# Bank assignment of the placement tiles in PSUM, their reuse waits, and the bank budget around them

A Trainium2 kernel in raw Bass, reviewed for correctness before it was run.

## The reference

~~~python
import numpy as np
import jax
import jax.numpy as jnp
def _softmax(x, axis=-1):
    return jax.nn.softmax(x, axis=axis)
def _gelu(x):
    return jax.nn.gelu(x, approximate=True)
def _silu(x):
    return jax.nn.silu(x)
def _sigmoid(x):
    return jax.nn.sigmoid(x)
def _layernorm(x, axis=-1, eps=1e-05):
    m = jnp.mean(x, axis=axis, keepdims=True)
    v = jnp.var(x, axis=axis, keepdims=True)
    return (x - m) / jnp.sqrt(v + eps)
def _scatter_add(tgt, idx, src, axis=0):
    return tgt.at[idx].add(src)
def _segment_sum(src, seg, n):
    return jax.ops.segment_sum(src, seg, n)
kernel_name = 'mk_gnn_preln_d1_gnn_r8_4d08a3'
def setup_inputs(seed: int=0):
    np.random.seed(seed)
    _w = jnp.asarray
    def _rec_inputs():
        import jax
        import jax.numpy as jnp
        _gk = jax.random.key(seed)
        x = -0.000202 + 1 * jax.random.normal(jax.random.fold_in(_gk, 1), (12500, 64), jnp.float32)
        src = jax.random.randint(jax.random.fold_in(_gk, 2), (400000,), 0, 12500, jnp.int32)
        dst = jax.random.randint(jax.random.fold_in(_gk, 3), (400000,), 0, 12500, jnp.int32)
        _o = jnp.argsort(dst, stable=True)
        src = src[_o]
        dst = dst[_o]
        edge_attr_32 = -5.16925e-05 + 1.00005 * jax.random.normal(jax.random.fold_in(_gk, 12), (400000, 32), jnp.float32)
        return (x, src, dst, edge_attr_32)
    x, src, dst, edge_attr_32 = _rec_inputs()
    def _L0_gnn_setup():
        import jax, jax.numpy as jnp
        import numpy as np
        N_NODES = 12500
        N_EDGES = 400000
        EDGE_OUT = 32
        HID = 128
        NODE_OUT = 64
        N_GRAPHS = 16
        key = jax.random.key(seed)
        ks = jax.random.split(key, 9)
        x = jax.random.normal(ks[0], (N_NODES, 64), dtype=jnp.float32)
        edge_index = jax.random.randint(ks[1], (2, N_EDGES), 0, N_NODES, dtype=jnp.int64)
        edge_attr = jax.random.normal(ks[2], (N_EDGES, EDGE_OUT), dtype=jnp.float32)
        u = jax.random.normal(ks[3], (N_GRAPHS, 1), dtype=jnp.float32)
        batch = jnp.sort(jax.random.randint(ks[4], (N_NODES,), 0, N_GRAPHS, dtype=jnp.int64))
        d_in = 3 * EDGE_OUT + 1
        W1 = jax.random.normal(ks[5], (d_in, HID), dtype=jnp.float32) / np.sqrt(d_in)
        b1 = jnp.zeros((HID,), dtype=jnp.float32)
        W2 = jax.random.normal(ks[6], (HID, NODE_OUT), dtype=jnp.float32) / np.sqrt(HID)
        b2 = jnp.zeros((NODE_OUT,), dtype=jnp.float32)
        return {'x': x, 'edge_index': edge_index, 'edge_attr': edge_attr, 'u': u, 'batch': batch, 'W1': W1, 'b1': b1, 'W2': W2, 'b2': b2}
    _L0_gnn_all = _L0_gnn_setup()
    _L0_gnn_in = {k: v for k, v in _L0_gnn_all.items() if k in ('u', 'W1', 'b1', 'W2', 'b2')}
    del _L0_gnn_all
    return {'x': x, 'src': src, 'dst': dst, 'edge_attr_32': edge_attr_32, 'L0_gnn_u': _L0_gnn_in['u'], 'L0_gnn_W1': _L0_gnn_in['W1'], 'L0_gnn_b1': _L0_gnn_in['b1'], 'L0_gnn_W2': _L0_gnn_in['W2'], 'L0_gnn_b2': _L0_gnn_in['b2']}
def reference(x, src, dst, edge_attr_32, L0_gnn_u, L0_gnn_W1, L0_gnn_b1, L0_gnn_W2, L0_gnn_b2):
    import jax
    import jax.numpy as jnp
    def _L0_gnn_ref(x, edge_index, edge_attr, u, batch, W1, b1, W2, b2):
        import jax, jax.numpy as jnp
        import numpy as np
        N_NODES = 12500
        N_EDGES = 400000
        EDGE_OUT = 32
        HID = 128
        NODE_OUT = 64
        N_GRAPHS = 16
        N = x.shape[0]
        row = edge_index[0]
        seg_sum = jax.ops.segment_sum(edge_attr, row, num_segments=N)
        seg_max = jax.ops.segment_max(edge_attr, row, num_segments=N)
        cnt = jax.ops.segment_sum(jnp.ones((edge_attr.shape[0], 1), edge_attr.dtype), row, num_segments=N)
        seg_mean = seg_sum / jnp.maximum(cnt, 1.0)
        seg_max = jnp.where(cnt > 0, seg_max, 0.0)
        h = jnp.concatenate([seg_sum, seg_max, seg_mean, u[batch]], axis=1)
        h = jax.nn.relu(h @ W1 + b1)
        return h @ W2 + b2
    edge_index = jnp.stack([src, dst])
    batch0 = jnp.zeros((12500,), jnp.int32)
    h = jnp.maximum(_layernorm(x, axis=-1), 0.0)
    x = x + _L0_gnn_ref(h, edge_index, edge_attr_32, L0_gnn_u, batch0, L0_gnn_W1, L0_gnn_b1, L0_gnn_W2, L0_gnn_b2)
    return x
_drawn_inputs = setup_inputs
def setup_inputs(seed=0):
    import zlib
    import numpy as np
    out = dict(_drawn_inputs(seed))
    spreads = {'L0_gnn_b1': (0.0, 0.289), 'L0_gnn_b2': (0.0, 0.1)}
    factors = {'L0_gnn_u': 3.002}
    for name, (base, spread) in spreads.items():
        noise = np.random.default_rng([zlib.crc32(name.encode()), seed]).standard_normal(out[name].shape)
        drawn = base * np.exp(spread * noise) if base else spread * noise
        out[name] = jnp.asarray(drawn.astype(out[name].dtype))
    for name, factor in factors.items():
        out[name] = (out[name] * factor).astype(out[name].dtype)
    return out
~~~

## The kernel before

This version failed with a data race:

~~~text
PsumBankConflict: PSUM bank conflict (core 0): DVE READ(place_ps) and the earlier PE WRITE(place_ps) both use PSUM bank 4, partitions 0-31, and nothing orders them: the earlier instruction is PE instruction #3163 and engine DVE is only synchronized with PE instructions through #3160. Two engines may not access one 2048-byte PSUM bank within the same 32-partition quadrant at the same time, reads included and whether or not their bytes overlap (here partitions 0-127 on PE and 0-127 on DVE): the bank is one single-ported RAM per partition and the hardware does not arbitrate. On trn2 the NEFF runs to completion and NRT reports TRAINIUM_NC_ERROR_TYPE_PSUM_COLLISION (NRT_EXEC_COMPLETED_WITH_ERR, code 1004), a colliding read can return corrupted data and a colliding Activation or DVE write is mostly dropped; measured for every pairing of a PE write, an Activation read or write and a DVE read or write in one block, clean across quadrants and across banks. Order the two with a semaphore wait, or put them on different banks. (neuron-cc's scheduler fences such pairs, in a pass concourse does not run; Tile serializes the accesses to each PSUM bank.)
Prior Instruction I-400 :  PE Matmult out=[dt.float32@place_ps_set+128:[[1024, 128], [1, 128]]] in=[dt.bfloat16@hot_owner_set+128:[[3200, 128], [1, 128]], dt.bfloat16@earlier_set+128:[[3200, 128], [1, 128]]] start_tensor_calc=False stop_tensor_calc=True tile_size=(128, 128) tile_position=(0, 0)  update:S[place_ready]++1
[cut]
~~~

~~~python
from contextlib import ExitStack
import numpy as np
import concourse.bass as bass
from concourse import mybir
FP32 = mybir.dt.float32
BF16 = mybir.dt.bfloat16
I32 = mybir.dt.int32
ALU = mybir.AluOpType
ACT = mybir.ActivationFunctionType
AXIS_X = mybir.AxisListType.X
FLT_MAX = float(np.finfo(np.float32).max)
def build(nc, x, src, edge_attr, u, w1, b1, w2, b2, out, rows):
    P = 128
    EDGES, FEAT = edge_attr.shape
    NODES, NODE_OUT = x.shape
    HID = w1.shape[1]
    BLOCKS = -(-NODES // P)
    TILES = EDGES // P
    GROUP = 5
    GROUPS = 5
    CHUNK = GROUP * GROUPS
    CHUNKS = TILES // CHUNK
    assert EDGES == P * CHUNK * CHUNKS
    WINDOW = 64
    SLOTS = 7
    ROUNDS = BLOCKS // SLOTS
    assert ROUNDS * SLOTS == BLOCKS
    CAT = 3 * FEAT
    FULL_P = NODES // BLOCKS
    REST = NODES - FULL_P * BLOCKS
    BANK_COLS = 512
    src_view = src.rearrange("(p t) -> p t", p=P)
    edge_view = edge_attr.rearrange("(p t) f -> p (t f)", p=P)
    ctx = ExitStack()
    with ctx:
        def sb(name, shape, dt):
            return ctx.enter_context(nc.sbuf_tensor(name, shape, dt))
        def ps(name, shape, dt):
            return ctx.enter_context(nc.psum_tensor(name, shape, dt))
        def sem(name):
            return ctx.enter_context(nc.semaphore(name))
        iota_i = sb("iota_i", [P, P], I32)
        iota_b = sb("iota_b", [P, P], BF16)
        iota_f = sb("iota_f", [P, WINDOW], FP32)
        before_f = sb("before_f", [P, P], FP32)
        before_b = sb("before_b", [P, P], BF16)
        ident_f = sb("ident_f", [P, P], FP32)
        ident_b = sb("ident_b", [P, P], BF16)
        zeros_b = sb("zeros_b", [P, P], BF16)
        zeros_f = sb("zeros_f", [P, P], FP32)
        src_i = sb("src_i", [P, TILES], I32)
        run_sum = sb("run_sum", [P, BLOCKS, FEAT], FP32)
        run_max = sb("run_max", [P, BLOCKS, FEAT], FP32)
        owner = run_sum[:, :, :].rearrange("p b f -> p (b f)")[:, 0:TILES]
        block_of = run_max[:, :, :].rearrange("p b f -> p (b f)")[:, 0:TILES]
        owner_c = sb("owner_c", [P, CHUNK], FP32)
        block_c = sb("block_c", [P, CHUNK], FP32)
        hot_block = sb("hot_block", [P, CHUNK, BLOCKS], BF16)
        hot_owner = sb("hot_owner", [P, CHUNK, P], BF16)
        hot_block_t = sb("hot_block_t", [BLOCKS, GROUPS, GROUP * P], BF16)
        hot_block_tf = sb("hot_block_tf", [BLOCKS, GROUPS, GROUP * P], FP32)
        earlier = sb("earlier", [P, GROUPS, GROUP * P], BF16)
        start_sb = sb("start_sb", [BLOCKS, GROUP, P], FP32)
        picked = sb("picked", [P, P], BF16)
        position_f = sb("position_f", [P, CHUNK], FP32)
        position = sb("position", [P, CHUNK], I32)
        edges = sb("edges", [P, GROUPS, GROUP * FEAT], FP32)
        count = sb("count", [BLOCKS, P], FP32)
        cumul = sb("cumul", [BLOCKS, P], FP32)
        block_base = sb("block_base", [BLOCKS, 1], FP32)
        offset = sb("offset", [BLOCKS, P], FP32)
        count_t = sb("count_t", [P, BLOCKS], FP32)
        left_t = sb("left_t", [P, BLOCKS], FP32)
        next_t = sb("next_t", [P, BLOCKS], FP32)
        most_p = sb("most_p", [P, 1], FP32)
        most = sb("most", [1, 1], FP32)
        passes_i = sb("passes_i", [1, 1], I32)
        window = sb("window", [P, SLOTS, WINDOW * FEAT], FP32)
        clipped = sb("clipped", [P, WINDOW * FEAT], FP32)
        window_at = sb("window_at", [P, SLOTS], I32)
        left_s = sb("left_s", [P, SLOTS], FP32)
        half = sb("half", [P, WINDOW], FP32)
        bound = sb("bound", [P, WINDOW], FP32)
        keep = sb("keep", [P, WINDOW], I32)
        part_sum = sb("part_sum", [P, SLOTS, FEAT], FP32)
        part_max = sb("part_max", [P, SLOTS, FEAT], FP32)
        divisor = sb("divisor", [P, BLOCKS], FP32)
        nonempty = sb("nonempty", [P, BLOCKS], FP32)
        w1_sb = sb("w1_sb", [CAT, HID], FP32)
        w1_u = sb("w1_u", [HID, 1], FP32)
        b1_sb = sb("b1_sb", [HID, 1], FP32)
        u_sb = sb("u_sb", [HID, 1], FP32)
        bias1 = sb("bias1", [HID, 1], FP32)
        w2_sb = sb("w2_sb", [HID, NODE_OUT], FP32)
        b2_sb = sb("b2_sb", [P, NODE_OUT], FP32)
        x_sb = sb("x_sb", [P, BLOCKS * NODE_OUT], FP32)
        cat = sb("cat", [P, SLOTS, CAT], FP32)
        cat_t = sb("cat_t", [CAT, SLOTS * P], FP32)
        hidden = sb("hidden", [HID, SLOTS * P], FP32)
        start_ps = ps("start_ps", [P, BANK_COLS], FP32)
        hot_t_ps = ps("hot_t_ps", [P, 2 * BANK_COLS], BF16)
        same_ps = ps("same_ps", [P, 2 * BANK_COLS], FP32)
        place_ps = ps("place_ps", [P, 2 * BANK_COLS], FP32)
        misc_ps = ps("misc_ps", [P, BANK_COLS], FP32)
        spare_ps = ps("spare_ps", [P, BANK_COLS], FP32)
        src_loaded = sem("src_loaded")
        weights_loaded = sem("weights_loaded")
        x_loaded = sem("x_loaded")
        pad_written = sem("pad_written")
        const_made = sem("const_made")
        const_cast = sem("const_cast")
        split_done = sem("split_done")
        chunk_copied = sem("chunk_copied")
        count_hot = sem("count_hot")
        counted = sem("counted")
        offset_step = sem("offset_step")
        offset_pe = sem("offset_pe")
        passes_ready = sem("passes_ready")
        hot_ready = sem("hot_ready")
        hot_transposed = sem("hot_transposed")
        hot_copied = sem("hot_copied")
        same_ready = sem("same_ready")
        earlier_ready = sem("earlier_ready")
        start_copied = sem("start_copied")
        start_moved = sem("start_moved")
        place_ready = sem("place_ready")
        picked_sum = sem("picked_sum")
        position_ready = sem("position_ready")
        edges_loaded = [sem(f"edges_loaded{k}") for k in range(GROUPS)]
        edges_sent = [sem(f"edges_sent{k}") for k in range(GROUPS)]
        group_begun = sem("group_begun")
        windows_placed = sem("windows_placed")
        window_loaded = [sem(f"window_loaded{s}") for s in range(SLOTS)]
        masks_made = sem("masks_made")
        window_clipped = sem("window_clipped")
        window_masked = sem("window_masked")
        window_reduced = sem("window_reduced")
        round_added = sem("round_added")
        pass_moved = sem("pass_moved")
        mlp_prep = sem("mlp_prep")
        cat_ready = sem("cat_ready")
        cat_transposed = sem("cat_transposed")
        cat_copied = sem("cat_copied")
        hidden_summed = sem("hidden_summed")
        hidden_ready = sem("hidden_ready")
        out_summed = sem("out_summed")
        out_ready = sem("out_ready")
        out_written = sem("out_written")
        def place_slot(j):
            return place_ps[:, j * P:(j + 1) * P]
        def group_before(c, g, back):
            return c * GROUPS + g - back
        block = ctx.enter_context(nc.Block())
        @block.sync
        def _(sp):
            sp.dma_start(src_i[:, :], src_view).then_inc(src_loaded, 16)
            sp.wait_ge(const_made, 3)
            sp.dma_start(rows[EDGES:EDGES + WINDOW, :].rearrange("(p r) f -> p (r f)", p=16),
                         zeros_f[0:16, :]).then_inc(pad_written, 16)
            sp.dma_start(w1_sb[:, :], w1[0:CAT, :]).then_inc(weights_loaded, 16)
            sp.dma_start(w1_u[:, :], w1[CAT, :].rearrange("(h o) -> h o", o=1)).then_inc(weights_loaded, 16)
            sp.dma_start(b1_sb[:, :], b1.rearrange("(h o) -> h o", o=1)).then_inc(weights_loaded, 16)
            sp.dma_start(u_sb[:, :], u[0:1, :].to_broadcast([HID, 1])).then_inc(weights_loaded, 16)
            sp.dma_start(w2_sb[:, :], w2[:, :]).then_inc(weights_loaded, 16)
            sp.dma_start(b2_sb[:, :], b2.rearrange("(o n) -> o n", o=1).to_broadcast([P, NODE_OUT]))\
                .then_inc(weights_loaded, 16)
            sp.wait_ge(const_cast, 5)
            sp.dma_start(x_sb[0:FULL_P, :], x[0:FULL_P * BLOCKS, :].rearrange("(p b) n -> p (b n)", b=BLOCKS))\
                .then_inc(x_loaded, 16)
            sp.dma_start(x_sb[FULL_P:FULL_P + 1, 0:REST * NODE_OUT],
                         x[FULL_P * BLOCKS:NODES, :].rearrange("(p b) n -> p (b n)", b=REST)).then_inc(x_loaded, 16)
            def load_group(c, k):
                at = (c * CHUNK + k * GROUP) * FEAT
                sp.dma_start(edges[:, k, :], edge_view[:, bass.ds(at, GROUP * FEAT)]).then_inc(edges_loaded[k], 16)
            for k in range(GROUPS):
                load_group(0, k)
            with sp.Fori(1, CHUNKS) as c:
                for k in range(GROUPS):
                    sp.wait_ge(edges_sent[k], c * (16 * GROUP))
                    load_group(c, k)
            sp.wait_ge(pad_written, 16)
            sp.wait_ge(out_ready, ROUNDS)
            sp.dma_start(out[0:FULL_P * BLOCKS, :].rearrange("(p b) n -> p (b n)", b=BLOCKS), x_sb[0:FULL_P, :])\
                .then_inc(out_written, 16)
            sp.dma_start(out[FULL_P * BLOCKS:NODES, :].rearrange("(p b) n -> p (b n)", b=REST),
                         x_sb[FULL_P:FULL_P + 1, 0:REST * NODE_OUT]).then_inc(out_written, 16)
            sp.wait_ge(out_written, 32)
        @block.gpsimd
        def _(pool):
            nc.gpsimd.memset(before_f[:, :], 1.0).then_inc(const_made, 1)
            nc.gpsimd.memset(ident_f[:, :], 0.0).then_inc(const_made, 1)
            nc.gpsimd.memset(zeros_f[:, :], 0.0).then_inc(const_made, 1)
            nc.gpsimd.iota(iota_i[:, :], pattern=[[1, P]], base=0, channel_multiplier=0).then_inc(const_made, 1)
            pool.wait_ge(const_made, 4)
            nc.gpsimd.affine_select(out=before_f[:, :], in_=before_f[:, :], compare_op=ALU.is_gt, fill=0.0,
                                    base=0, pattern=[[1, P]], channel_multiplier=-1).then_inc(const_made, 1)
            nc.gpsimd.affine_select(out=ident_f[:, :], in_=ident_f[:, :], compare_op=ALU.not_equal, fill=1.0,
                                    base=0, pattern=[[1, P]], channel_multiplier=-1).then_inc(const_made, 1)
            with pool.Fori(0, CHUNKS) as c:
                for k in range(GROUPS):
                    pool.wait_ge(position_ready, c * GROUPS + (k + 1))
                    pool.wait_ge(edges_loaded[k], c * 16 + 16)
                    pool.sem_inc(group_begun, 1)
                    for j in range(GROUP):
                        t = k * GROUP + j
                        nc.gpsimd.indirect_dma_start(
                            out=rows[:, :], out_offset=bass.IndirectOffsetOnAxis(ap=position[:, t:t + 1], axis=0),
                            in_=edges[:, k, j * FEAT:(j + 1) * FEAT], in_offset=None).then_inc(edges_sent[k], 16)
            for k in range(GROUPS):
                pool.wait_ge(edges_sent[k], CHUNKS * GROUP * 16)
            pool.wait_ge(pad_written, 16)
            pool.wait_ge(passes_ready, 1)
            passes = pool.value_load(passes_i[0:1, 0:1], min_val=1, max_val=-(-EDGES // WINDOW))
            with pool.Fori(0, passes * ROUNDS) as i:
                pool.wait_ge(windows_placed, i + 1)
                pool.sem_inc(group_begun, 1)
                for s in range(SLOTS):
                    nc.gpsimd.indirect_dma_start(
                        out=window[:, s, :], out_offset=None, in_=rows[:, :],
                        in_offset=bass.IndirectOffsetOnAxis(ap=window_at[:, s:s + 1], axis=0))\
                        .then_inc(window_loaded[s], 16)
        @block.tensor
        def _(pe):
            pe.wait_ge(const_cast, 5)
            nc.tensor.matmul(start_ps[0:BLOCKS, 0:P], zeros_b[:, 0:BLOCKS], zeros_b[:, :], start=True, stop=False)
            with pe.Fori(0, CHUNKS) as c:
                for g in range(GROUPS):
                    pe.wait_ge(count_hot, c * GROUPS + (g + 1))
                    for j in range(GROUP):
                        t = g * GROUP + j
                        last = nc.tensor.matmul(start_ps[0:BLOCKS, 0:P], hot_block[:, t, :], hot_owner[:, t, :],
                                                start=False, stop=False)
                    last.then_inc(counted, 1)
            nc.tensor.matmul(start_ps[0:BLOCKS, 0:P], zeros_b[:, 0:BLOCKS], zeros_b[:, :], start=False, stop=True)\
                .then_inc(counted, 1)
            pe.wait_ge(offset_step, 2)
            nc.tensor.matmul(misc_ps[0:BLOCKS, 0:1], before_f[0:BLOCKS, 0:BLOCKS], cumul[:, P - 1:P],
                             start=True, stop=True).then_inc(offset_pe, 1)
            pe.wait_ge(offset_step, 4)
            nc.tensor.matmul(start_ps[0:BLOCKS, 0:P], ident_f[0:BLOCKS, 0:BLOCKS], offset[:, :],
                             start=True, stop=False, skip_group_check=True).then_inc(start_moved, 1)
            nc.tensor.transpose(misc_ps[:, 128:128 + BLOCKS], offset[:, :], ident_f[0:BLOCKS, 0:BLOCKS])
            nc.tensor.transpose(misc_ps[:, 256:256 + BLOCKS], count[:, :], ident_f[0:BLOCKS, 0:BLOCKS])\
                .then_inc(offset_pe, 1)
            pe.wait_ge(offset_step, 7)
            nc.tensor.transpose(spare_ps[0:1, 0:P], most_p[:, :], ident_f[:, :]).then_inc(offset_pe, 1)
            def transpose_hot(n, g):
                pe.wait_ge(hot_ready, n + 1)
                for j in range(GROUP):
                    last = nc.tensor.transpose(hot_t_ps[0:BLOCKS, j * P:(j + 1) * P],
                                               hot_block[:, g * GROUP + j, :], ident_b[:, :])
                last.then_inc(hot_transposed, 1)
            def match_blocks(n, g):
                pe.wait_ge(hot_copied, n + 1)
                for j in range(GROUP):
                    hot = hot_block_t[:, g, j * P:(j + 1) * P]
                    last = nc.tensor.matmul(same_ps[:, j * P:(j + 1) * P], hot, hot, start=True, stop=True)
                last.then_inc(same_ready, 1)
            def place_group(n, g, first):
                pe.wait_ge(earlier_ready, n + 1)
                for j in range(GROUP):
                    t = g * GROUP + j
                    pe.wait_ge(start_copied, n * GROUP + (j + 1))
                    nc.tensor.matmul(start_ps[0:BLOCKS, 0:P], hot_block[:, t, :], hot_owner[:, t, :],
                                     start=False, stop=False, skip_group_check=True).then_inc(start_moved, 1)
                    if not first:
                        pe.wait_ge(picked_sum, n * GROUP + (j + 1 - GROUP))
                    nc.tensor.matmul(place_slot(j), hot_block_tf[:, g, j * P:(j + 1) * P], start_sb[:, j, :],
                                     start=True, stop=False)
                    nc.tensor.matmul(place_slot(j), earlier[:, g, j * P:(j + 1) * P], hot_owner[:, t, :],
                                     start=False, stop=True).then_inc(place_ready, 1)
            def step(c, g, first_chunk):
                n = c * GROUPS + g
                if not (first_chunk and g == 0):
                    pe.wait_ge(hot_copied, n)
                transpose_hot(n, g)
                if not (first_chunk and g < 2):
                    place_group(n - 2, (g - 2) % GROUPS, first_chunk and g == 2)
                if not (first_chunk and g == 0):
                    pe.wait_ge(earlier_ready, n)
                match_blocks(n, g)
            for g in range(GROUPS):
                step(0, g, True)
            with pe.Fori(1, CHUNKS) as c:
                for g in range(GROUPS):
                    step(c, g, False)
            for g in (GROUPS - 2, GROUPS - 1):
                place_group((CHUNKS - 1) * GROUPS + g, g, False)
            spans = [(0, 4), (4, SLOTS)]
            cat_banks = [same_ps[0:CAT, 0:BANK_COLS], same_ps[0:CAT, BANK_COLS:2 * BANK_COLS]]
            hid_banks = [place_ps[:, 0:BANK_COLS], place_ps[:, BANK_COLS:2 * BANK_COLS]]
            pe.wait_ge(mlp_prep, 4)
            with pe.Fori(0, ROUNDS) as r:
                pe.wait_ge(cat_ready, r + 1)
                for n, (a, z) in enumerate(spans):
                    for s in range(a, z):
                        last = nc.tensor.transpose(cat_banks[n][:, (s - a) * P:(s - a + 1) * P], cat[:, s, :],
                                                   ident_f[:, :])
                    last.then_inc(cat_transposed, 1)
                for n, (a, z) in enumerate(spans):
                    pe.wait_ge(cat_copied, 2 * r + (n + 1))
                    nc.tensor.matmul(hid_banks[n][:, 0:(z - a) * P], w1_sb[:, :], cat_t[:, a * P:z * P],
                                     start=True, stop=True).then_inc(hidden_summed, 1)
                for n, (a, z) in enumerate(spans):
                    pe.wait_ge(hidden_ready, 2 * r + (n + 1))
                    for s in range(a, z):
                        last = nc.tensor.matmul(misc_ps[:, s * NODE_OUT:(s + 1) * NODE_OUT],
                                                hidden[:, s * P:(s + 1) * P], w2_sb[:, :], start=True, stop=True)
                last.then_inc(out_summed, 1)
        @block.scalar
        def _(act):
            def copy_hot(n, g):
                act.wait_ge(hot_transposed, n + 1)
                nc.scalar.activation(hot_block_t[:, g, :], hot_t_ps[0:BLOCKS, 0:GROUP * P], ACT.Copy)
                nc.scalar.activation(hot_block_tf[:, g, :], hot_t_ps[0:BLOCKS, 0:GROUP * P], ACT.Copy)\
                    .then_inc(hot_copied, 1)
            def copy_starts(n, first):
                for j in range(GROUP):
                    act.wait_ge(start_moved, n * GROUP + (j + 1))
                    if not first:
                        act.wait_ge(place_ready, n * GROUP + (j + 1 - GROUP))
                    nc.scalar.activation(start_sb[:, j, :], start_ps[0:BLOCKS, 0:P], ACT.Copy)\
                        .then_inc(start_copied, 1)
            def step(c, g, first_chunk):
                n = c * GROUPS + g
                copy_hot(n, g)
                if not (first_chunk and g < 2):
                    copy_starts(n - 2, first_chunk and g == 2)
            for g in range(GROUPS):
                step(0, g, True)
            with act.Fori(1, CHUNKS) as c:
                for g in range(GROUPS):
                    step(c, g, False)
            for g in (GROUPS - 2, GROUPS - 1):
                copy_starts((CHUNKS - 1) * GROUPS + g, False)
            act.wait_ge(mlp_prep, 4)
            with act.Fori(0, ROUNDS) as r:
                for n, (a, z) in enumerate([(0, 4), (4, SLOTS)]):
                    act.wait_ge(cat_transposed, 2 * r + (n + 1))
                    nc.scalar.activation(cat_t[:, a * P:z * P], same_ps[0:CAT, n * BANK_COLS:n * BANK_COLS + (z - a) * P],
                                         ACT.Copy).then_inc(cat_copied, 1)
                for n, (a, z) in enumerate([(0, 4), (4, SLOTS)]):
                    act.wait_ge(hidden_summed, 2 * r + (n + 1))
                    nc.scalar.activation(hidden[:, a * P:z * P], place_ps[:, n * BANK_COLS:n * BANK_COLS + (z - a) * P],
                                         ACT.Relu, bias=bias1[:, 0:1]).then_inc(hidden_ready, 1)
        @block.vector
        def _(dve):
            nc.vector.memset(zeros_b[:, :], 0.0).then_inc(const_cast, 1)
            nc.vector.memset(x_sb[:, :], 0.0).then_inc(const_cast, 1)
            dve.wait_ge(const_made, 6)
            nc.vector.tensor_copy(iota_b[:, :], iota_i[:, :])
            nc.vector.tensor_copy(iota_f[:, :], iota_i[:, 0:WINDOW]).then_inc(const_cast, 1)
            nc.vector.tensor_copy(before_b[:, :], before_f[:, :]).then_inc(const_cast, 1)
            nc.vector.tensor_copy(ident_b[:, :], ident_f[:, :]).then_inc(const_cast, 1)
            dve.wait_ge(src_loaded, 16)
            nc.vector.tensor_copy(block_of, src_i[:, :]).then_inc(split_done, 1)
            dve.wait_ge(split_done, 1)
            nc.vector.tensor_scalar(src_i[:, :], block_of, -(BLOCKS - 1) / 2, 1.0 / BLOCKS, ALU.add, ALU.mult)\
                .then_inc(split_done, 1)
            dve.wait_ge(split_done, 2)
            nc.vector.tensor_copy(owner, src_i[:, :]).then_inc(split_done, 1)
            dve.wait_ge(split_done, 3)
            nc.vector.scalar_tensor_tensor(block_of, owner, -float(BLOCKS), block_of,
                                           ALU.mult, ALU.add).then_inc(split_done, 1)
            dve.wait_ge(split_done, 4)
            dve.wait_ge(const_cast, 5)
            def copy_chunk(c, copies):
                nc.vector.tensor_copy(owner_c[:, :], owner[:, bass.ds(c * CHUNK, CHUNK)])
                nc.vector.tensor_copy(block_c[:, :], block_of[:, bass.ds(c * CHUNK, CHUNK)]).then_inc(chunk_copied, 1)
                dve.wait_ge(chunk_copied, copies)
            def make_hot(g, done):
                for j in range(GROUP):
                    t = g * GROUP + j
                    nc.vector.tensor_scalar(hot_block[:, t, :], iota_b[:, 0:BLOCKS], block_c[:, t:t + 1], None,
                                            ALU.is_equal)
                    last = nc.vector.tensor_scalar(hot_owner[:, t, :], iota_b[:, :], owner_c[:, t:t + 1], None,
                                                   ALU.is_equal)
                last.then_inc(done, 1)
            copy_chunk(0, 1)
            for g in range(GROUPS):
                make_hot(g, count_hot)
            with dve.Fori(1, CHUNKS) as c:
                dve.wait_ge(count_hot, c * GROUPS)
                copy_chunk(c, c + 1)
                for g in range(GROUPS):
                    dve.wait_ge(counted, c * GROUPS + (g + 1 - GROUPS))
                    make_hot(g, count_hot)
            dve.wait_ge(counted, CHUNKS * GROUPS + 1)
            nc.vector.tensor_copy(count[:, :], start_ps[0:BLOCKS, 0:P]).then_inc(offset_step, 1)
            dve.wait_ge(offset_step, 1)
            nc.vector.tensor_tensor_scan(cumul[:, :], count[:, :], zeros_f[0:BLOCKS, :], 0.0, ALU.add, ALU.add)\
                .then_inc(offset_step, 1)
            dve.wait_ge(offset_pe, 1)
            dve.wait_ge(offset_step, 2)
            nc.vector.tensor_copy(block_base[:, :], misc_ps[0:BLOCKS, 0:1]).then_inc(offset_step, 1)
            dve.wait_ge(offset_step, 3)
            nc.vector.scalar_tensor_tensor(offset[:, :], cumul[:, :], block_base[:, 0:1], count[:, :],
                                           ALU.add, ALU.subtract).then_inc(offset_step, 1)
            dve.wait_ge(offset_pe, 2)
            nc.vector.tensor_copy(next_t[:, :], misc_ps[:, 128:128 + BLOCKS]).then_inc(offset_step, 1)
            nc.vector.tensor_copy(count_t[:, :], misc_ps[:, 256:256 + BLOCKS]).then_inc(offset_step, 1)
            dve.wait_ge(offset_step, 6)
            nc.vector.reduce_max(most_p[:, :], count_t[:, :], axis=AXIS_X).then_inc(offset_step, 1)
            nc.vector.tensor_copy(left_t[:, :], count_t[:, :]).then_inc(offset_step, 1)
            dve.wait_ge(offset_pe, 3)
            nc.vector.reduce_max(most[:, :], spare_ps[0:1, 0:P], axis=AXIS_X).then_inc(offset_step, 1)
            dve.wait_ge(offset_step, 9)
            nc.vector.tensor_scalar(passes_i[:, :], most[:, :], (WINDOW - 1) / 2, 1.0 / WINDOW, ALU.add, ALU.mult)\
                .then_inc(passes_ready, 1)
            def mark_earlier(n, g):
                dve.wait_ge(same_ready, n + 1)
                nc.vector.tensor_tensor(earlier[:, g, :].rearrange("p (j m) -> p j m", j=GROUP),
                                        same_ps[:, 0:GROUP * P].rearrange("p (j m) -> p j m", j=GROUP),
                                        before_b[:, :].unsqueeze(1).to_broadcast([P, GROUP, P]), ALU.mult)\
                    .then_inc(earlier_ready, 1)
            def pick_positions(c, g, n, first):
                for j in range(GROUP):
                    t = g * GROUP + j
                    dve.wait_ge(place_ready, n * GROUP + (j + 1))
                    nc.vector.tensor_tensor_reduce(out=picked[:, :], in0=place_slot(j), in1=hot_owner[:, t, :],
                                                   scale=1.0, scalar=0.0, op0=ALU.mult, op1=ALU.add,
                                                   accum_out=position_f[:, t:t + 1]).then_inc(picked_sum, 1)
                dve.wait_ge(picked_sum, (n + 1) * GROUP)
                if not first:
                    dve.wait_ge(edges_sent[g], c * (16 * GROUP))
                nc.vector.tensor_copy(position[:, g * GROUP:(g + 1) * GROUP], position_f[:, g * GROUP:(g + 1) * GROUP])\
                    .then_inc(position_ready, 1)
            def step(c, g, first_chunk):
                n = c * GROUPS + g
                make_hot(g, hot_ready)
                if not (first_chunk and g == 0):
                    mark_earlier(n - 1, (g - 1) % GROUPS)
                if not (first_chunk and g < 2):
                    if g < 2:
                        pick_positions(c - 1, (g - 2) % GROUPS, n - 2, False)
                    else:
                        pick_positions(c, g - 2, n - 2, first_chunk)
            dve.wait_ge(count_hot, CHUNKS * GROUPS)
            copy_chunk(0, CHUNKS + 1)
            for g in range(GROUPS):
                step(0, g, True)
            with dve.Fori(1, CHUNKS) as c:
                dve.wait_ge(hot_ready, c * GROUPS)
                copy_chunk(c, c + (CHUNKS + 1))
                for g in range(GROUPS):
                    step(c, g, False)
            last_group = CHUNKS * GROUPS - 1
            mark_earlier(last_group, GROUPS - 1)
            pick_positions(CHUNKS - 1, GROUPS - 2, last_group - 1, False)
            pick_positions(CHUNKS - 1, GROUPS - 1, last_group, False)
            nc.vector.memset(run_sum[:, :, :], 0.0)
            nc.vector.memset(run_max[:, :, :], -FLT_MAX).then_inc(round_added, 1)
            dve.wait_ge(round_added, 1)
            dve.wait_ge(passes_ready, 1)
            passes = dve.value_load(passes_i[0:1, 0:1], min_val=1, max_val=-(-EDGES // WINDOW))
            ahead = SLOTS * ROUNDS
            with dve.Fori(0, passes) as q:
                with dve.Fori(0, ROUNDS) as r:
                    i = q * ROUNDS + r
                    nc.vector.tensor_copy(window_at[:, :], next_t[:, bass.ds(r * SLOTS, SLOTS)])
                    nc.vector.tensor_copy(left_s[:, :], left_t[:, bass.ds(r * SLOTS, SLOTS)])\
                        .then_inc(windows_placed, 1)
                    dve.wait_ge(windows_placed, i + 1)
                    for s in range(SLOTS):
                        w = window[:, s, :]
                        k = i * SLOTS + s
                        nc.vector.tensor_scalar(half[:, :], iota_f[:, :], left_s[:, s:s + 1], 0.5,
                                                ALU.is_lt, ALU.subtract).then_inc(masks_made, 1)
                        dve.wait_ge(masks_made, k * 2 + 1)
                        nc.vector.tensor_scalar(bound[:, :], half[:, :], FLT_MAX, 2.0, ALU.mult, ALU.mult)
                        nc.vector.tensor_scalar(keep[:, :], half[:, :], 0.5, -1.0, ALU.add, ALU.mult)\
                            .then_inc(masks_made, 1)
                        dve.wait_ge(masks_made, k * 2 + 2)
                        dve.wait_ge(window_loaded[s], i * 16 + 16)
                        nc.vector.tensor_tensor(clipped[:, :].rearrange("p (r f) -> p r f", f=FEAT),
                                                w.rearrange("p (r f) -> p r f", f=FEAT),
                                                bound[:, :].unsqueeze(2).to_broadcast([P, WINDOW, FEAT]), ALU.min)\
                            .then_inc(window_clipped, 1)
                        nc.vector.tensor_tensor(w.bitcast(I32).rearrange("p (r f) -> p r f", f=FEAT),
                                                w.bitcast(I32).rearrange("p (r f) -> p r f", f=FEAT),
                                                keep[:, :].unsqueeze(2).to_broadcast([P, WINDOW, FEAT]),
                                                ALU.bitwise_and).then_inc(window_masked, 1)
                        dve.wait_ge(window_clipped, k + 1)
                        nc.vector.tensor_reduce(part_max[:, s, :], clipped[:, :].rearrange("p (r f) -> p f r", f=FEAT),
                                                AXIS_X, ALU.max)
                        dve.wait_ge(window_masked, k + 1)
                        nc.vector.tensor_reduce(part_sum[:, s, :], w.rearrange("p (r f) -> p f r", f=FEAT),
                                                AXIS_X, ALU.add).then_inc(window_reduced, 1)
                        dve.wait_ge(window_reduced, k + 1)
                    mine = bass.ds(r * SLOTS, SLOTS)
                    nc.vector.tensor_tensor(run_max[:, mine, :], run_max[:, mine, :], part_max[:, :, :], ALU.max)
                    nc.vector.tensor_tensor(run_sum[:, mine, :], run_sum[:, mine, :], part_sum[:, :, :], ALU.add)\
                        .then_inc(round_added, 1)
                    dve.wait_ge(round_added, i + 2)
                nc.vector.tensor_scalar(next_t[:, :], next_t[:, :], float(WINDOW), float(EDGES), ALU.add, ALU.min)
                nc.vector.tensor_scalar(left_t[:, :], left_t[:, :], float(WINDOW), None, ALU.subtract)\
                    .then_inc(pass_moved, 1)
                dve.wait_ge(pass_moved, q + 1)
            dve.wait_ge(weights_loaded, 6 * 16)
            dve.wait_ge(x_loaded, 32)
            nc.vector.tensor_scalar(divisor[:, :], count_t[:, :], 1.0, None, ALU.max).then_inc(mlp_prep, 1)
            nc.vector.tensor_scalar(nonempty[:, :], count_t[:, :], 0.0, None, ALU.is_gt).then_inc(mlp_prep, 1)
            nc.vector.scalar_tensor_tensor(bias1[:, :], w1_u[:, :], u_sb[:, 0:1], b1_sb[:, :], ALU.mult, ALU.add)\
                .then_inc(mlp_prep, 1)
            nc.vector.tensor_tensor(x_sb[:, :].rearrange("p (b n) -> p b n", n=NODE_OUT),
                                    x_sb[:, :].rearrange("p (b n) -> p b n", n=NODE_OUT),
                                    b2_sb[:, :].unsqueeze(1).to_broadcast([P, BLOCKS, NODE_OUT]), ALU.add)\
                .then_inc(mlp_prep, 1)
            dve.wait_ge(mlp_prep, 4)
            nc.vector.reciprocal(divisor[:, :], divisor[:, :]).then_inc(mlp_prep, 1)
            dve.wait_ge(mlp_prep, 5)
            with dve.Fori(0, ROUNDS) as r:
                mine = bass.ds(r * SLOTS, SLOTS)
                nc.vector.tensor_copy(cat[:, :, 0:FEAT], run_sum[:, mine, :])
                nc.vector.tensor_tensor(cat[:, :, FEAT:2 * FEAT], run_max[:, mine, :],
                                        nonempty[:, mine].unsqueeze(2).to_broadcast([P, SLOTS, FEAT]), ALU.mult)
                nc.vector.tensor_tensor(cat[:, :, 2 * FEAT:CAT], run_sum[:, mine, :],
                                        divisor[:, mine].unsqueeze(2).to_broadcast([P, SLOTS, FEAT]), ALU.mult)\
                    .then_inc(cat_ready, 1)
                dve.wait_ge(out_summed, r + 1)
                cols = bass.ds(r * (SLOTS * NODE_OUT), SLOTS * NODE_OUT)
                nc.vector.tensor_tensor(x_sb[:, cols], x_sb[:, cols], misc_ps[:, 0:SLOTS * NODE_OUT], ALU.add)\
                    .then_inc(out_ready, 1)
                dve.wait_ge(out_ready, r + 1)
def kernel(x, src, dst, edge_attr_32, L0_gnn_u, L0_gnn_W1, L0_gnn_b1, L0_gnn_W2, L0_gnn_b2):
    import concourse.bacc as bacc
    from concourse.bass_utils import run_bass_kernel_spmd
    nc = bacc.Bacc("TRN2", target_bir_lowering=False, num_devices=1)
    given = {"x": x, "src": src, "edge_attr": edge_attr_32, "u": L0_gnn_u, "w1": L0_gnn_W1, "b1": L0_gnn_b1,
             "w2": L0_gnn_W2, "b2": L0_gnn_b2}
    arrays, aps = {}, {}
    for name, value in given.items():
        a = np.ascontiguousarray(value)
        arrays[f"in_{name}"] = a
        aps[name] = nc.dram_tensor(f"in_{name}", a.shape, mybir.dt.from_np(a.dtype), kind="ExternalInput").ap()
    edges, feat = aps["edge_attr"].shape
    out = nc.dram_tensor("out", aps["x"].shape, FP32, kind="ExternalOutput").ap()
    rows = nc.dram_tensor("sorted_rows", (edges + 64, feat), FP32, kind="Internal").ap()
    build(nc, aps["x"], aps["src"], aps["edge_attr"], aps["u"], aps["w1"], aps["b1"], aps["w2"], aps["b2"], out, rows)
    r = run_bass_kernel_spmd(nc, [arrays], core_ids=[0])
    return r.results[0]["out"]
~~~

## The change

The placement loop computes, for each 128-edge tile, a [128, 128] table of target positions on the tensor engine, and the vector engine picks one entry per edge from it. The change gives consecutive tiles different PSUM banks by spreading the five slots of a group over three banks with the pattern 0, 1, 0, 1, 2. Before each write the tensor engine waits until the vector engine has finished with the previous user of that bank. The third bank comes from dropping `spare_ps`; the single transpose that used it now goes through `misc_ps`.

~~~diff
--- before.py
+++ after.py
@@ -99,11 +99,10 @@
         hidden = sb("hidden", [HID, SLOTS * P], FP32)
         start_ps = ps("start_ps", [P, BANK_COLS], FP32)
         hot_t_ps = ps("hot_t_ps", [P, 2 * BANK_COLS], BF16)
         same_ps = ps("same_ps", [P, 2 * BANK_COLS], FP32)
-        place_ps = ps("place_ps", [P, 2 * BANK_COLS], FP32)
+        place_ps = ps("place_ps", [P, 3 * BANK_COLS], FP32)
         misc_ps = ps("misc_ps", [P, BANK_COLS], FP32)
-        spare_ps = ps("spare_ps", [P, BANK_COLS], FP32)
         src_loaded = sem("src_loaded")
         weights_loaded = sem("weights_loaded")
         x_loaded = sem("x_loaded")
         pad_written = sem("pad_written")
@@ -145,12 +144,12 @@
         hidden_ready = sem("hidden_ready")
         out_summed = sem("out_summed")
         out_ready = sem("out_ready")
         out_written = sem("out_written")
+        PLACE_BANK = [0, 1, 0, 1, 2]
+        PLACE_USER = [3, 3, 2, 2, 5]
         def place_slot(j):
-            return place_ps[:, j * P:(j + 1) * P]
-        def group_before(c, g, back):
-            return c * GROUPS + g - back
+            return place_ps[:, PLACE_BANK[j] * BANK_COLS:PLACE_BANK[j] * BANK_COLS + P]
         block = ctx.enter_context(nc.Block())
         @block.sync
         def _(sp):
             sp.dma_start(src_i[:, :], src_view).then_inc(src_loaded, 16)
@@ -242,9 +241,9 @@
             nc.tensor.transpose(misc_ps[:, 128:128 + BLOCKS], offset[:, :], ident_f[0:BLOCKS, 0:BLOCKS])
             nc.tensor.transpose(misc_ps[:, 256:256 + BLOCKS], count[:, :], ident_f[0:BLOCKS, 0:BLOCKS])\
                 .then_inc(offset_pe, 1)
             pe.wait_ge(offset_step, 7)
-            nc.tensor.transpose(spare_ps[0:1, 0:P], most_p[:, :], ident_f[:, :]).then_inc(offset_pe, 1)
+            nc.tensor.transpose(misc_ps[0:1, 0:P], most_p[:, :], ident_f[:, :]).then_inc(offset_pe, 1)
             def transpose_hot(n, g):
                 pe.wait_ge(hot_ready, n + 1)
                 for j in range(GROUP):
                     last = nc.tensor.transpose(hot_t_ps[0:BLOCKS, j * P:(j + 1) * P],
@@ -262,10 +261,10 @@
                     t = g * GROUP + j
                     pe.wait_ge(start_copied, n * GROUP + (j + 1))
                     nc.tensor.matmul(start_ps[0:BLOCKS, 0:P], hot_block[:, t, :], hot_owner[:, t, :],
                                      start=False, stop=False, skip_group_check=True).then_inc(start_moved, 1)
-                    if not first:
-                        pe.wait_ge(picked_sum, n * GROUP + (j + 1 - GROUP))
+                    if not first or PLACE_USER[j] <= j:
+                        pe.wait_ge(picked_sum, n * GROUP + (j + 1 - PLACE_USER[j]))
                     nc.tensor.matmul(place_slot(j), hot_block_tf[:, g, j * P:(j + 1) * P], start_sb[:, j, :],
                                      start=True, stop=False)
                     nc.tensor.matmul(place_slot(j), earlier[:, g, j * P:(j + 1) * P], hot_owner[:, t, :],
                                      start=False, stop=True).then_inc(place_ready, 1)
@@ -402,9 +401,9 @@
             dve.wait_ge(offset_step, 6)
             nc.vector.reduce_max(most_p[:, :], count_t[:, :], axis=AXIS_X).then_inc(offset_step, 1)
             nc.vector.tensor_copy(left_t[:, :], count_t[:, :]).then_inc(offset_step, 1)
             dve.wait_ge(offset_pe, 3)
-            nc.vector.reduce_max(most[:, :], spare_ps[0:1, 0:P], axis=AXIS_X).then_inc(offset_step, 1)
+            nc.vector.reduce_max(most[:, :], misc_ps[0:1, 0:P], axis=AXIS_X).then_inc(offset_step, 1)
             dve.wait_ge(offset_step, 9)
             nc.vector.tensor_scalar(passes_i[:, :], most[:, :], (WINDOW - 1) / 2, 1.0 / WINDOW, ALU.add, ALU.mult)\
                 .then_inc(passes_ready, 1)
             def mark_earlier(n, g):
~~~

## The check

The check is the build for the chip, then a run in the instruction-level simulator with its race detector on. The run must end, and the outputs must be finite and agree with the reference within bounds. The ways it can end:

A. it passes
B. a data race: two accesses to the same memory (SBUF, PSUM or DRAM) that nothing orders, a PSUM bank conflict among them
C. a semaphore race: a wait that different increments can meet, or an increment or clear that is not ordered with a wait and can change what the wait sees
D. deadlock or hang: instructions wait on each other for ever, whether the build finds the cycle, the simulator stops, or the run times out
E. NaN or inf turns up in an output or on the way
F. wrong values: finite, but they differ from the reference by more than the check allows
G. a read of memory that was never written or still holds another tile's data, or an access out of bounds
H. the build refuses the kernel: no space, an operand or instruction that the hardware rules do not allow, or a check of the builder such as low-precision accumulation
I. the chip stops the program with an error

## The review, before the run

**Bank budget.** `start_ps` takes 1 bank, `hot_t_ps` 1 (1024 bf16), `same_ps` 2, `place_ps` 3 and `misc_ps` 1. That is 8 of 8. No use of `spare_ps` or `group_before` remains.

**Placement banks (PE writes, DVE reads).** The Trainium skill's PSUM page makes the hazard per bank and quadrant, so the previous user of the bank matters, not of the slot. The wait is `n * GROUP + (j + 1 - PLACE_USER[j])`:
- j=0 needs pick (n-1, 2), the count 5n-2. The code gives 5n+1-3.
- j=1 needs (n-1, 3), 5n-1. The code gives 5n+2-3.
- j=2 needs (n, 0), 5n+1. The code gives 5n+3-2.
- j=3 needs (n, 1), 5n+2. The code gives 5n+4-2.
- j=4 needs (n-1, 4), 5n. The code gives 5n+5-5.

In the first group, `not first or PLACE_USER[j] <= j` keeps only the waits for j=2 and j=3 (counts 1 and 2), which is right. DVE reads after `place_ready`, which is incremented by the second matmul of the pair. The next PE write goes to the other bank or waits. `start=True` clears written-bits for the whole bank, but no other accumulation group is open there.

**Deadlock.** PE now waits inside a group for picks of the same group.
- PE reaches `place_group(n-2)` in step n. DVE reaches `pick_positions` for n-2 after `mark_earlier(n-1)`, which needs `same_ready` = n.
- PE raised that in `match_blocks(n-1)`, one step earlier.
- In the tail, DVE's `mark_earlier(last_group, ...)` depends on the last `match_blocks`, which precedes both tail `place_group` calls.
- ACT's `copy_starts` waits on `start_moved`, which PE raises before its new wait. There is no cycle.

**`misc_ps` reuse.** PE transposes `most_p` after `offset_step` >= 7. DVE's reads of `misc_ps` are steps 3, 5 and 6. The new read follows `offset_pe` >= 3. The next PE write to the bank is in the MLP, behind `mlp_prep`.

**Other PSUM.**
- `hot_t_ps` is guarded by `hot_copied`, and `same_ps` by `earlier_ready` before `match_blocks`.
- `start_ps` alternates between `start_moved` and `start_copied`.
- The MLP uses banks 0 and 1 of `place_ps`; `hidden_ready` and `cat_copied` close each round.

**SBUF reuse.**
- `hot_block` and `hot_owner` for group n+5 are rewritten after all picks of n.
- `position` is rewritten after `edges_sent[g]` reaches 80c, the sum of all five scatters of every earlier chunk.
- `edges` reloads on the same counts. The final count is 125 × 80 = 10000.
- `window_at` is rewritten after the waits for `window_loaded[s]`, and the refill of `window` waits for `windows_placed`.

**Unordered same-engine accesses.** `picked` is rewritten by consecutive DVE instructions with no semaphore. `w` is masked in place after `clipped` read it. These are write-after-write and write-after-read in one in-order queue. The read-after-write pairs, the dangerous kind on the Trainium skill's "VectorE: DVE Perf Modes" page, all have waits.

**DRAM.** Scatters to `rows` overlap one another and the pad write. Their real addresses are disjoint: start plus rank is a permutation of 0..399999, and the pad is rows 400000..400063. Gathers wait for all scatters and `pad_written`. This is safe if overlap is judged by resolved addresses; treating each scatter as touching all of `rows` would report a race. The previous run stopped before any scatter, so **this deserves the least trust**.

**Numerics.**
- The owner quotient has a fraction within ±0.495, so rounding to nearest gives it exactly; truncation would not.
- Positions stay below 2^24. `accum_out` is fp32 although `picked` is bf16.
- Masked maxima use ±FLT_MAX without overflow, and empty nodes become zero. Every gathered row is initialised.
- Each gather index fetches 64 consecutive rows. The largest start, 400000, ends exactly at the tensor's end.

Chances: A 0.66, B 0.14, C 0.03, D 0.04, E 0.02, F 0.05, G 0.03, H 0.02, I 0.01.

Forecast: A

## The result

The version failed with a data race.

~~~text
RaceCondition: Single-core race (core 0)
WRITE(picked) without proper synchronization with prior op WRITE(picked) which is DVE instruction #6555, but this WRITE is only synchronized with DVE instructions through #6553.
Prior Instruction I-1432 : DVE TENSOR_TENSOR_REDUCE wait:S[place_ready]>=1 out=[dt.bfloat16@picked_set:[[128, 128], [1, 128]], dt.float32@position_f_set:[[25, 128], [1, 1]]] in=[dt.float32@place_ps_set:[[1536, 128], [1, 128]], dt.bfloat16@hot_owner_set:[[3200, 128], [1, 128]], 0, 1] isa_opcode=174 verify=True op_name=TENSOR_TENSOR_REDUCE rd1_en=True subdim=0 shape=CustomDveShape.TTSS imm2=0.0 row=1 perf_max=0 stateful=False 
Current Instruction I-1434 : DVE TENSOR_TENSOR_REDUCE wait:S[place_ready]>=2 out=[dt.bfloat16@picked_set:[[128, 128], [1, 128]], dt.float32@position_f_set+1:[[25, 128], [1, 1]]] in=[dt.float32@place_ps_set+512:[[1536, 128], [1, 128]], dt.bfloat16@hot_owner_set+128:[[3200, 128], [1, 128]], 0, 1] isa_opcode=174 verify=True op_name=TENSOR_TENSOR_REDUCE rd1_en=True subdim=0 shape=CustomDveShape.TTSS imm2=0.0 row=1 perf_max=0 stateful=False 
~~~

## The repair

A later version passed the same check. Against the failing version:

~~~diff
--- before.py
+++ after.py
@@ -61,7 +61,7 @@
         hot_block_tf = sb("hot_block_tf", [BLOCKS, GROUPS, GROUP * P], FP32)
         earlier = sb("earlier", [P, GROUPS, GROUP * P], BF16)
         start_sb = sb("start_sb", [BLOCKS, GROUP, P], FP32)
-        picked = sb("picked", [P, P], BF16)
+        picked = sb("picked", [P, GROUP, P], BF16)
         position_f = sb("position_f", [P, CHUNK], FP32)
         position = sb("position", [P, CHUNK], I32)
         edges = sb("edges", [P, GROUPS, GROUP * FEAT], FP32)
@@ -416,7 +416,7 @@
                 for j in range(GROUP):
                     t = g * GROUP + j
                     dve.wait_ge(place_ready, n * GROUP + (j + 1))
-                    nc.vector.tensor_tensor_reduce(out=picked[:, :], in0=place_slot(j), in1=hot_owner[:, t, :],
+                    nc.vector.tensor_tensor_reduce(out=picked[:, j, :], in0=place_slot(j), in1=hot_owner[:, t, :],
                                                    scale=1.0, scalar=0.0, op0=ALU.mult, op1=ALU.add,
                                                    accum_out=position_f[:, t:t + 1]).then_inc(picked_sum, 1)
                 dve.wait_ge(picked_sum, (n + 1) * GROUP)
~~~

## Which parts matter

Each of these was run through the same check:

- only the part of the repair at lines 64 to 64 (from `picked = sb("picked", [P, P], BF16)`) of the failing version: was refused by the build ("AssertionError: custom_op TENSOR_TENSOR_REDUCE: free size mismatch: AP[0] has 128 elements per partition, AP[1] has 640 elements per partition /   line 345, in build: @block.vector /   line 440, in _: step(0, g, True)")
- only the part of the repair at lines 419 to 419 (from `nc.vector.tensor_tensor_reduce(out=picked[:, :], in0=place_slot(j), in`) of the failing version: was refused by the build ("IndexError: too many indices for AP: access pattern is 2-dimensional, but 3 were indexed /   line 345, in build: @block.vector /   line 440, in _: step(0, g, True)")

## Why

**The fault.** `picked` is one [128, 128] buffer, declared as `picked = sb("picked", [P, P], BF16)`. In `pick_positions` each of the five trips over `j` writes all of it:

`nc.vector.tensor_tensor_reduce(out=picked[:, :], in0=place_slot(j), in1=hot_owner[:, t, :],`

The only wait between two of these is `dve.wait_ge(place_ready, n * GROUP + (j + 1))`. The wait on the vector engine's own count, `dve.wait_ge(picked_sum, (n + 1) * GROUP)`, comes after the loop. Inside a group, no semaphore wait orders one pick after the pick just before it.

**Which two instructions.** The prior instruction waits for `place_ready` >= 1 and writes `position_f` at offset 0. The current one waits for >= 2 and writes offset 1. Since `n * GROUP + (j + 1)` gives 1 and 2, these are j=0 and j=1 of n=0.

**Why the semaphore does not order them.** `place_ready` could carry an order only if the tensor engine had waited, directly or through another engine, for the earlier pick. For j=1 in the first group the test `if not first or PLACE_USER[j] <= j:` is false, because 3 > 1, and the scalar engine, whose `start_copied` the tensor engine does wait for, waits for no pick. So `place_ready` = 2 says nothing about pick 0.

The message has the engine synchronized through #6553, with the prior write at #6555. One reading fits. `transpose_hot(2, 2)` waited for `hot_ready` >= 3, which covers the last instruction of `make_hot(2)`. `mark_earlier(1)` and pick 0 follow it. The numbering itself is not printed.

The same gap recurs within each group. Pick 2 is ordered after pick 0 through the tensor engine's wait for count 5n+1, but not after pick 1. Pick 3 is ordered after pick 1, but not after pick 2. Pick 4 gains nothing further from its wait for 5n.

**The change did not create it.** The buffer and its writes are the same in the version before, which stopped first on the PSUM bank conflict. With that conflict out of the way the run reached the second pick.

**The repair.** `picked` becomes `[P, GROUP, P]` and the output becomes `picked[:, j, :]`. The five picks of a group now write disjoint bytes. The next write to a given slice belongs to the next group and follows `dve.wait_ge(picked_sum, (n + 1) * GROUP)`, which covers all five earlier picks. This removes the unordered overlap itself; it does not hide it from the checker.

The two edited lines are one repair. With only the declaration changed, the build refuses 128 elements against 640. With only the output changed, it refuses a third index on a two-dimensional access pattern. Neither refusal tests the race, so the cause rests on the message and on the full repair passing.

**What has nothing to do with it.** The repaired version keeps the three-bank `place_ps`, `PLACE_BANK`, `PLACE_USER` and the move of the `most_p` transpose into `misc_ps`, and it passes.

**Not settled.** A wait for `picked_sum` of n * GROUP + j before each pick after the first of a group should also order the writes, at the cost of a stall per pick (not run).

## On a chip

Harm to the results looks unlikely: nothing in the kernel reads `picked`, and the value that is used goes through `accum_out` to a separate column of `position_f`, read only after `dve.wait_ge(picked_sum, (n + 1) * GROUP)`. This rests on the code; the Trainium skill's page "VectorE: DVE Perf Modes" reports stale same-engine read-after-write but no measurement of two overlapping writes, so what the bytes of `picked` would hold on silicon is not shown.

## The review in hindsight

The review had the right buffer in hand and dismissed it: "`picked` is rewritten by consecutive DVE instructions with no semaphore", then "These are write-after-write and write-after-read in one in-order queue." It assumed without checking that queue order counts as synchronization for two writes. The in-place mask of `w` after `clipped` reads it has no wait between, and the repaired version passes with it; the two writes of `picked` were reported.

The code gave a hint. Another scratch buffer, `clipped`, is rewritten only after `dve.wait_ge(window_reduced, k + 1)`, whereas `picked` has neither a wait nor a slot per trip. Asking what the wait for `place_ready` >= 2 proves about pick 0 would have shown that only issue order separates the two writes: by the review's own account the first group keeps only the waits for j=2 and j=3.

The review put its least trust in overlapping DRAM scatters. The repaired version passes with those unchanged. Its account of banks, reuse counts and progress is consistent with that pass.

## What to carry to other kernels

In code with hand-placed semaphores, list every buffer that successive instructions of one engine write, throwaway outputs of fused reductions included, and find the wait that proves the earlier write complete. The vector engine's issue order did not count for two writes here (the tensor engine's successive matmuls into `start_ps` inside one group of the counting loop have no wait between them, and the repaired version passes), and a wait on another engine counts only if a chain of waits leads from it back to the earlier write. When one reported race is fixed, look again at the rest of the same loop, since the first report can hide a second that was already there.
